# A change to a kernel

A Trainium2 kernel in Tile for eight cores. Each change is traced through the code before it is run; then its result is given, and at the end why.

## The inputs

From the reference program:

~~~python
kernel_name = 'mk_cond_resid_d2_seqx_r2_4a87ed'
_drawn_inputs = setup_float32
def setup_float32(seed: int=0):
    np.random.seed(seed)
    _w = jnp.asarray
    def _rec_inputs():
        import jax
        import jax.numpy as jnp
        _rk = jax.random.key(0)
        x = -0.000125 + 0.9999 * jax.random.normal(jax.random.fold_in(_rk, 1), (4, 1024, 512), jnp.float32)
        _lenS = 1024 - jax.random.randint(jax.random.fold_in(_rk, 7), (4,), 0, max(1, 1024 // 4) + 1, jnp.int32)
        _lenS2 = 1024 - jax.random.randint(jax.random.fold_in(_rk, 8), (4,), 0, max(1, 1024 // 4) + 1, jnp.int32)
        cond_1024 = 0.00513981 + 1.0024 * jax.random.normal(jax.random.fold_in(_rk, 11), (4, 512), jnp.float32)
        return (x, cond_1024)
    x, cond_1024 = _rec_inputs()
    def _L0_cond_setup():
        import jax, jax.numpy as jnp
        import numpy as np
        IN_FEATURES = 512
        OUT_FEATURES = 512
        BATCH = 32
        SEQ = 512
        EPS = 1e-08
        key = jax.random.key(0)
        k1, k2, k3 = jax.random.split(key, 3)
        Efou = jax.random.normal(k1, (BATCH, SEQ, IN_FEATURES), dtype=jnp.float32)
        y = jax.random.normal(k2, (BATCH, IN_FEATURES), dtype=jnp.float32)
        weight = jax.random.normal(k3, (IN_FEATURES, OUT_FEATURES), dtype=jnp.float32)
        return {'Efou': Efou, 'y': y, 'weight': weight}
    _L0_cond_all = _L0_cond_setup()
    _L0_cond_in = {k: v for k, v in _L0_cond_all.items() if k in ('weight',)}
    del _L0_cond_all
    def _L1_cond_setup():
        import jax, jax.numpy as jnp
        import numpy as np
        D, HS, HE, E, K = (512, 1024, 512, 8, 2)
        B, T = (4, 512)
        N_SHARED = 1
        key = jax.random.key(0)
        ks = jax.random.split(key, 9)
        g = lambda k, shape, s: jax.random.normal(k, shape, jnp.float32) * s
        return {'x': g(ks[0], (B, T, D), 1.0), 't_emb': g(ks[1], (B, D), 1.0), 'router_W': g(ks[2], (2 * D, E), 0.01), 'router_bias': jnp.zeros((E,), jnp.float32), 'w1': g(ks[3], (D, HS), 0.02), 'w3': g(ks[4], (D, HS), 0.02), 'w2': g(ks[5], (HS, D), 0.02), 'W1e': g(ks[6], (E, D, HE), 0.02), 'W2e': g(ks[7], (E, HE, D), 0.02)}
    _L1_cond_all = _L1_cond_setup()
    _L1_cond_in = {k: v for k, v in _L1_cond_all.items() if k in ('router_W', 'router_bias', 'w1', 'w3', 'w2', 'W1e', 'W2e')}
    del _L1_cond_all
    return {'x': x, 'cond_1024': cond_1024, 'L0_cond_weight': _L0_cond_in['weight'], 'L1_cond_router_W': _L1_cond_in['router_W'], 'L1_cond_router_bias': _L1_cond_in['router_bias'], 'L1_cond_w1': _L1_cond_in['w1'], 'L1_cond_w3': _L1_cond_in['w3'], 'L1_cond_w2': _L1_cond_in['w2'], 'L1_cond_W1e': _L1_cond_in['W1e'], 'L1_cond_W2e': _L1_cond_in['W2e']}
def setup_float32(seed=0):
    import zlib
    import numpy as np
    out = dict(_drawn_inputs(seed))
    spreads = {'L1_cond_router_bias': (0.0, 0.769)}
    factors = {'L1_cond_router_W': 19.985}
    for name, (base, spread) in spreads.items():
        noise = np.random.default_rng([zlib.crc32(name.encode()), seed]).standard_normal(out[name].shape)
        drawn = base * np.exp(spread * noise) if base else spread * noise
        out[name] = jnp.asarray(drawn.astype(out[name].dtype))
    for name, factor in factors.items():
        out[name] = (out[name] * factor).astype(out[name].dtype)
    return out
def setup_inputs():
    return {k: jnp.asarray(v).astype(jnp.bfloat16) for k, v in setup_float32(0).items()}
~~~

## The kernel

This version passes the check below.

~~~python
from contextlib import ExitStack
from concourse import bass, mybir
from concourse.libnrt import PhysicalAddress, get_dma_mask_from_physical, logical_to_physical_core_id
BF = mybir.dt.bfloat16
F32 = mybir.dt.float32
U32 = mybir.dt.uint32
I32 = mybir.dt.int32
ALU = mybir.AluOpType
ACTF = mybir.ActivationFunctionType
AX = mybir.AxisListType
T = 512
NT = 4
K = 4
MAXT = 15
BASET = 10
LATE = 7
NP = 8
def input_shard_spec():
    return {
        "x": (("core_a", "core_b"), "hbm", None),
        "cond_1024": (("core_a", "core_b"), None),
    }
def kernel(tc, ins, outs):
    nc = tc.nc
    V = nc.vector
    x, cond = ins["x"], ins["cond_1024"]
    out = outs[0]
    W0d, W1d, W2d = ins["L0_cond_weight"], ins["L1_cond_W1e"], ins["L1_cond_W2e"]
    xd = nc.dram_tensor("x2_rows", [T, 512], BF)
    yd = nc.dram_tensor("y_rows", [2 * T, 512], BF)
    with ExitStack() as es:
        C = es.enter_context(tc.sbuf_pool(name="const", bufs=1))
        W = es.enter_context(tc.sbuf_pool(name="work", bufs=2))
        S4 = es.enter_context(tc.sbuf_pool(name="silu", bufs=6))
        WR = es.enter_context(tc.sbuf_pool(name="w1ring", bufs=4))
        R = es.enter_context(tc.sbuf_pool(name="routed", bufs=3))
        PS = es.enter_context(tc.psum_pool(name="ps", bufs=2))
        PT = es.enter_context(tc.psum_pool(name="pt", bufs=2))
        PH = es.enter_context(tc.psum_pool(name="ph", bufs=2))
        PY = es.enter_context(tc.psum_pool(name="py", bufs=2))
        early = ExitStack()
        E = early.enter_context(tc.sbuf_pool(name="early", bufs=1))
        xn = E.tile([128, NT, 512], BF, name="xn")
        w0 = E.tile([128, K, 512], BF, name="w0")
        c4 = C.tile([4, 128], BF, name="c4")
        def load_w0(eng, j):
            eng.dma_start(out=w0[:, 2 * j:2 * j + 2, :],
                          in_=W0d[256 * j:256 * j + 256, :].rearrange("(k p) c -> p k c", p=128))
        nc.scalar.dma_start(out=c4[:], in_=cond[0, :].rearrange("(k p) -> k p", p=128))
        for j in range(2):
            nc.sync.dma_start(out=xn[:, 2 * j:2 * j + 2, :],
                              in_=x[0, 256 * j:256 * j + 256, :].rearrange("(i p) c -> p i c", p=128))
        load_w0(nc.scalar, 0)
        load_w0(nc.sync, 1)
        rw = C.tile([128, 8, 8], BF, name="rw")
        nc.sync.dma_start(out=rw[:], in_=ins["L1_cond_router_W"].rearrange("(k p) e -> p k e", p=128))
        rb = C.tile([128, 8], BF, name="rb")
        nc.sync.dma_start(out=rb[:], in_=ins["L1_cond_router_bias"][:].unsqueeze(0).to_broadcast([128, 8]))
        w1 = C.tile([128, K, 1024], BF, name="w1")
        w3 = C.tile([128, K, 1024], BF, name="w3")
        for j in range(2):
            c = slice(512 * j, 512 * j + 512)
            nc.sync.dma_start(out=w1[:, :, c], in_=ins["L1_cond_w1"][:, c].rearrange("(k p) c -> p k c", p=128))
            nc.sync.dma_start(out=w3[:, :, c], in_=ins["L1_cond_w3"][:, c].rearrange("(k p) c -> p k c", p=128))
        w2 = C.tile([128, 8, 512], BF, name="w2")
        nc.sync.dma_start(out=w2[:], in_=ins["L1_cond_w2"].rearrange("(k p) c -> p k c", p=128))
        ET = mybir.EngineType
        order = ExitStack()
        order.enter_context(tc.manual_schedule(engines={ET.PE, ET.DVE, ET.Activation, ET.Pool, ET.SP}))
        wz = C.tile([128, 512], BF, name="wz")
        V.memset(wz[:], 0.0)
        ones1 = C.tile([128, 1], BF, name="ones1")
        V.memset(ones1[:], 1.0)
        onesM = C.tile([128, 128], BF, name="onesM")
        V.memset(onesM[:], 1.0)
        mhalf = C.tile([128, K], F32, name="mhalf")
        V.memset(mhalf[:], -0.5)
        ident = C.tile([128, 128], BF, name="ident")
        nc.gpsimd.affine_select(out=ident[:], in_=onesM[:], pattern=[[1, 128]], compare_op=ALU.is_equal,
                                fill=0.0, base=0, channel_multiplier=-1)
        wu = PY.tile([128, 512], F32, name="py")
        for _ in range(6):
            nc.tensor.matmul(wu[:, :], wz[:, 0:128], wz[:, :], start=True, stop=True)
        dummy = C.tile([128, 1], F32, name="dummy")
        nc.scalar.activation(dummy[:], wz[:, 0:1], ACTF.Sigmoid)
        cps = PY.tile([128, K], BF, name="py")
        nc.tensor.transpose(cps[:, :], c4[:, :], ident[:4, :4])
        cT = C.tile([128, K], F32, name="cT")
        V.tensor_copy(cT[:], cps[:, :])
        ys = C.tile([128, K], F32, name="ys")
        V.tensor_scalar(out=ys[:], in0=cT[:], scalar1=float(512.0 ** -0.5), scalar2=None, op0=ALU.mult)
        xT = E.tile([128, K, T], BF, name="xT")
        we = E.tile([128, K, 512], BF, name="we")
        sq = E.tile([128, K, 512], BF, name="sq")
        tps = []
        for k in range(K):
            tp = (PT, PT, PS, PS)[k].tile([128, T], BF, name=("pt", "pt", "ps", "ps")[k])
            for i in range(NT):
                nc.tensor.transpose(tp[:, i * 128:(i + 1) * 128], xn[:, i, k * 128:(k + 1) * 128], ident[:])
            tps.append(tp)
        def make_we(k):
            V.tensor_scalar(out=we[:, k, :], in0=w0[:, k, :], scalar1=ys[:, k:k + 1], scalar2=None, op0=ALU.mult)
        V.tensor_copy(xT[:, 0, :], tps[0][:, :])
        nc.scalar.copy(xT[:, 1, :], tps[1][:, :])
        make_we(0)
        nc.scalar.activation(sq[:, 0, :], w0[:, 0, :], ACTF.Square, scale=ys[:, 0:1])
        V.tensor_copy(xT[:, 2, :], tps[2][:, :])
        nc.scalar.copy(xT[:, 3, :], tps[3][:, :])
        for k in range(1, K):
            make_we(k)
        nc.scalar.activation(sq[:, 2, :], w0[:, 2, :], ACTF.Square, scale=ys[:, 2:3])
        for k in (1, 3):
            V.tensor_tensor(out=sq[:, k, :], in0=we[:, k, :], in1=we[:, k, :], op=ALU.mult)
        cB = C.tile([128, K, 128], BF, name="cB")
        for k in range(K):
            nc.gpsimd.tensor_copy(cB[:, k, :], cT[:, k:k + 1].to_broadcast([128, 128]))
        ps4 = [P.tile([128, T], F32, name=n) for P, n in ((PT, "pt"), (PT, "pt"), (PH, "ph"), (PH, "ph"))]
        vps = PY.tile([128, K], F32, name="py")
        for k in range(K):
            for o in range(K):
                nc.tensor.matmul(ps4[o][:, :], we[:, k, o * 128:(o + 1) * 128], xT[:, k, :], start=k == 0, stop=k == K - 1)
            if k == 1:
                for o in range(K):
                    for j in range(K):
                        nc.tensor.matmul(vps[:, o:o + 1], sq[:, j, o * 128:(o + 1) * 128], ones1[:, :], start=j == 0, stop=j == K - 1)
        ve = C.tile([128, K], F32, name="ve")
        V.tensor_scalar(out=ve[:], in0=vps[:, :], scalar1=1e-8, scalar2=None, op0=ALU.add)
        d = C.tile([128, K], F32, name="d")
        nc.gpsimd.tensor_tensor(out=d[:], in0=ve[:], in1=mhalf[:], op=ALU.pow)
        def iota(name, shape, pattern, base=0, cm=0, dt=F32):
            t = C.tile(shape, dt, name=name)
            nc.gpsimd.iota(t[:], pattern=pattern, base=base, channel_multiplier=cm,
                           allow_small_or_imprecise_dtypes=True)
            return t
        iota8 = iota("iota8", [128, 8], [[1, 8]])
        iotaS = iota("iotaS", [128, 128], [[1, 128]], base=1, dt=BF)
        tneg = iota("tneg", [128, MAXT], [[-128, MAXT]], base=1)
        iotaT = iota("iotaT", [1, MAXT], [[1, MAXT]])
        iota512 = iota("iota512", [128, T], [[1, T]])
        thr = iota("thr", [128, 8, 4], [[0, 8], [128, 4]])
        MV = C.tile([128, NT, MAXT, 6], BF, name="MV")
        for j, step, base, cm in ((0, 0, 0, 1), (1, 128, 0, 0), (2, 0, 0, 0), (3, 0, 0, 1), (4, 128, -2048, 0)):
            nc.gpsimd.iota(MV[:, :, :, j:j + 1], pattern=[[step, NT], [0, MAXT], [0, 1]], base=base,
                           channel_multiplier=cm, allow_small_or_imprecise_dtypes=True)
        off = iota("off", [128, 2], [[2048, 2]])
        tri = C.tile([128, 128], BF, name="tri")
        nc.gpsimd.affine_select(out=tri[:], in_=onesM[:], pattern=[[1, 128]], compare_op=ALU.is_gt,
                                fill=0.0, base=0, channel_multiplier=-1)
        ut = C.tile([128, 8, 8], F32, name="ut")
        nc.gpsimd.memset(ut[:], 1.0)
        nc.gpsimd.affine_select(out=ut[:], in_=ut[:], pattern=[[1, 8], [-1, 8]], compare_op=ALU.is_ge,
                                fill=0.0, base=0, channel_multiplier=0)
        x2T = C.tile([128, K, T], BF, name="x2T")
        g = C.tile([128, 8, T], BF, name="g")
        sh = {}
        def shared_mm(h, w, pool, name, ks=range(K)):
            if (h, w) not in sh:
                sh[h, w] = pool.tile([128, T], F32, name=name)
            wt = w1 if w == 0 else w3
            for k in ks:
                nc.tensor.matmul(sh[h, w][:, :], wt[:, k, h * 128:(h + 1) * 128], x2T[:, k, :], start=k == 0, stop=k == K - 1)
        def shared_sig(h):
            sg = S4.tile([128, T], BF, name="sg")
            h1 = S4.tile([128, T], BF, name="h1")
            h3 = S4.tile([128, T], BF, name="h3")
            nc.scalar.activation(sg[:], sh[h, 0][:, :], ACTF.Sigmoid)
            nc.scalar.copy(h1[:], sh[h, 0][:, :])
            nc.scalar.copy(h3[:], sh[h, 1][:, :])
            def product():
                V.tensor_tensor(out=h1[:], in0=h1[:], in1=sg[:], op=ALU.mult)
                V.tensor_tensor(out=g[:, h, :], in0=h1[:], in1=h3[:], op=ALU.mult)
            return product
        def half(n):
            h, w = divmod(n, 2)
            shared_mm(h, w, PS, "ps")
            if w == 0:
                th = W.tile([128, T], F32, name="th")
                sl = W.tile([128, T], BF, name="slt")
                nc.scalar.activation(th[:], sh[h, 0][:, :], ACTF.Tanh, scale=0.5)
                V.scalar_tensor_tensor(out=sl[:], in0=th[:], scalar=1.0, in1=sh[h, 0][:, :], op0=ALU.add, op1=ALU.mult)
                sh[h, 2] = sl
            else:
                V.scalar_tensor_tensor(out=g[:, h, :], in0=sh[h, 1][:, :], scalar=0.5, in1=sh[h, 2][:], op0=ALU.mult, op1=ALU.mult)
        x2n = C.tile([128, NT, 512], BF, name="x2n")
        lp = PY.tile([128, NT, 8], F32, name="py")
        for i in range(NT):
            for k in range(K):
                nc.tensor.matmul(lp[:, i, :], cB[:, k, :], rw[:, 4 + k, :], start=i == 0 and k == 0, stop=False)
        tpn = {}
        def trans(i, ks=range(K)):
            if i not in tpn:
                tpn[i] = PT.tile([128, 512], BF, name="pt")
            for k in ks:
                nc.tensor.transpose(tpn[i][:, k * 128:(k + 1) * 128], x2T[:, k, i * 128:(i + 1) * 128], ident[:])
        for o in range(K):
            V.scalar_tensor_tensor(out=x2T[:, o, :], in0=ps4[o][:, :], scalar=d[:, o:o + 1], in1=xT[:, o, :],
                                   op0=ALU.mult, op1=ALU.add)
            for i in range(NT):
                nc.tensor.matmul(lp[:, i, :], x2T[:, o, i * 128:(i + 1) * 128], rw[:, o, :], start=False, stop=o == K - 1 and i == NT - 1)
            shared_mm(0, 0, PS, "ps", [o])
            shared_mm(0, 1, PS, "ps", [o])
        s = C.tile([128, NT, 8], F32, name="s")
        nc.scalar.activation(s[:], lp[:, :, :], ACTF.Sigmoid)
        trans(0)
        nc.scalar.copy(x2n[:, 0, :], tpn[0][:, :])
        trans(1)
        nc.scalar.copy(x2n[:, 1, :], tpn[1][:, :])
        shared_mm(1, 0, PH, "ph")
        mul = {0: shared_sig(0)}
        sel = C.tile([128, NT, 8], F32, name="sel")
        V.tensor_tensor(out=sel[:], in0=s[:], in1=rb[:].unsqueeze(1).to_broadcast([128, NT, 8]), op=ALU.add)
        m8 = C.tile([128, NT, 8], F32, name="m8")
        ix = C.tile([128, NT, 8], U32, name="ix")
        for i in range(NT):
            V.max(m8[:, i, :], sel[:, i, :])
        for i in range(NT):
            V.max_index(ix[:, i, :], m8[:, i, :], sel[:, i, :])
        OH = C.tile([128, 2, NT, 8], F32, name="OH")
        V.tensor_tensor(out=OH[:], in0=iota8[:].unsqueeze(1).unsqueeze(1).to_broadcast([128, 2, NT, 8]),
                        in1=ix[:, :, 0:2].rearrange("p i k -> p k i").unsqueeze(3).to_broadcast([128, 2, NT, 8]), op=ALU.is_equal)
        M = C.tile([128, NT, 8], BF, name="M")
        V.tensor_tensor(out=M[:], in0=OH[:, 0], in1=OH[:, 1], op=ALU.add)
        ct = PY.tile([128, 8], F32, name="py")
        rk = PY.tile([128, NT, 8], F32, name="py")
        for i in range(NT):
            nc.tensor.matmul(ct[:, :], onesM[:], M[:, i, :], start=i == 0, stop=i == NT - 1)
        for i in range(NT):
            nc.tensor.matmul(rk[:, i, :], tri[:], M[:, i, :], start=True, stop=i == 0)
            for j in range(i):
                nc.tensor.matmul(rk[:, i, :], onesM[:], M[:, j, :], start=False, stop=j == i - 1)
        trans(2)
        nc.scalar.copy(x2n[:, 2, :], tpn[2][:, :])
        trans(3)
        nc.scalar.copy(x2n[:, 3, :], tpn[3][:, :])
        for j in range(2):
            nc.sync.dma_start(out=xd[j * 256:j * 256 + 256, :].rearrange("(i p) c -> p i c", p=128),
                              in_=x2n[:, 2 * j:2 * j + 2, :])
        shared_mm(1, 1, PH, "ph")
        mul[1] = shared_sig(1)
        nv = C.tile([128, 2, 8], F32, name="nv")
        gt = C.tile([128, 8, 4], F32, name="gt")
        V.tensor_tensor(out=gt[:], in0=ct[:, :].unsqueeze(2).to_broadcast([128, 8, 4]), in1=thr[:], op=ALU.is_gt)
        V.tensor_scalar(out=nv[:, 1, :], in0=ct[:, :], scalar1=0.0, scalar2=None, op0=ALU.is_gt)
        V.reduce_sum(nv[:, 0, :], gt[:], axis=AX.X)
        cq = C.tile([128, 2, 8, 8], F32, name="cq")
        cum = C.tile([128, 2, 8], F32, name="cum")
        V.tensor_tensor(out=cq[:], in0=ut[:].unsqueeze(1).to_broadcast([128, 2, 8, 8]),
                        in1=nv[:].unsqueeze(2).to_broadcast([128, 2, 8, 8]), op=ALU.mult)
        V.reduce_sum(cum[:], cq[:], axis=AX.X)
        regx = C.tile([1, MAXT], I32, name="regx")
        la = C.tile([1, 2, MAXT, 8], F32, name="la")
        regs = C.tile([1, 16], I32, name="regs")
        rege = C.tile([1, 8], I32, name="rege")
        regn = C.tile([1, 2], I32, name="regn")
        le = C.tile([1, 8, 8], F32, name="le")
        V.tensor_tensor(out=le[:], in0=cum[0:1, 1, :].unsqueeze(1).to_broadcast([1, 8, 8]),
                        in1=iota8[0:1, :].unsqueeze(2).to_broadcast([1, 8, 8]), op=ALU.is_le)
        V.tensor_tensor(out=la[:, 0], in0=cum[0:1, 0, :].unsqueeze(1).to_broadcast([1, MAXT, 8]),
                        in1=iotaT[:].unsqueeze(2).to_broadcast([1, MAXT, 8]), op=ALU.is_le)
        excl = C.tile([128, 8], F32, name="excl")
        V.tensor_tensor(out=excl[:], in0=cum[:, 0, :], in1=nv[:, 0, :], op=ALU.subtract)
        lasta = C.tile([1, 1], F32, name="lasta")
        V.tensor_scalar(out=lasta[:], in0=cum[0:1, 1, 7:8], scalar1=-1.0, scalar2=None, op0=ALU.add)
        ea = C.tile([1, 8], F32, name="ea")
        V.reduce_sum(ea[:], le[:], axis=AX.X)
        spos = C.tile([128, NT, 8], F32, name="spos")
        V.scalar_tensor_tensor(out=spos[:], in0=excl[:].unsqueeze(1).to_broadcast([128, NT, 8]), scalar=128.0,
                               in1=rk[:, :, :], op0=ALU.mult, op1=ALU.add)
        V.tensor_scalar(out=rege[:], in0=ea[:], scalar1=7.0, scalar2=None, op0=ALU.min)
        sp2 = C.tile([128, 2, NT, 8], F32, name="sp2")
        V.tensor_tensor(out=sp2[:], in0=OH[:], in1=spos[:].unsqueeze(1).to_broadcast([128, 2, NT, 8]), op=ALU.mult)
        slot = C.tile([128, 2, NT], F32, name="slot")
        V.reduce_sum(slot[:], sp2[:], axis=AX.X)
        V.tensor_tensor(out=la[:, 1], in0=la[:, 0], in1=nv[0:1, 1, :].unsqueeze(1).to_broadcast([1, MAXT, 8]), op=ALU.mult)
        V.tensor_copy(regn[:], cum[0:1, :, 7])
        dp = C.tile([128, 2, NT, MAXT], F32, name="dp")
        V.tensor_tensor(out=dp[:], in0=slot[:].unsqueeze(3).to_broadcast([128, 2, NT, MAXT]),
                        in1=tneg[:].unsqueeze(1).unsqueeze(1).to_broadcast([128, 2, NT, MAXT]), op=ALU.add)
        at = C.tile([1, 2, MAXT], F32, name="at")
        V.reduce_sum(at[:], la[:], axis=AX.X)
        hh = C.tile([128, 2, NT, MAXT], F32, name="hh")
        V.scalar_tensor_tensor(out=hh[:], in0=dp[:], scalar=128.0, in1=dp[:], op0=ALU.is_le, op1=ALU.mult)
        V.tensor_scalar(out=regx[:], in0=at[:, 0], scalar1=7.0, scalar2=None, op0=ALU.min)
        V.tensor_scalar(out=regs[:, 0:MAXT], in0=at[:, 1], scalar1=lasta[:], scalar2=None, op0=ALU.min)
        q = C.tile([128, NT, MAXT], F32, name="q")
        V.tensor_tensor(out=q[:], in0=hh[:, 0], in1=hh[:, 1], op=ALU.max)
        V.tensor_scalar(out=MV[:, :, :, 5], in0=hh[:, 1], scalar1=0.0, scalar2=512.0, op0=ALU.is_gt, op1=ALU.mult)
        early.close()
        G = es.enter_context(tc.sbuf_pool(name="gathered", bufs=BASET))
        L = es.enter_context(tc.sbuf_pool(name="late", bufs=1))
        Ps, ips, idfs, xgs, dsts = {}, {}, {}, {}, {}
        def onehot(t):
            Ps[t] = R.tile([128, NT, 128], BF, name="P")
            for i in range(NT):
                V.tensor_scalar(out=Ps[t][:, i, :], in0=iotaS[:], scalar1=q[:, i, t:t + 1], scalar2=None, op0=ALU.is_equal)
        def inverse(t):
            ips[t] = PY.tile([128, 2, 3], F32, name="py")
            for i in range(NT):
                nc.tensor.matmul(ips[t][:, :, :], Ps[t][:, i, :], MV[:, i, t, :], start=i == 0, stop=i == NT - 1)
        def gather(t):
            idfs[t] = R.tile([128, 2], F32, name="idf")
            V.reduce_sum(idfs[t][:], ips[t][:, :, :], axis=AX.X)
            idx = G.tile([128, 2], I32, name="idx")
            V.tensor_tensor(out=idx[:], in0=idfs[t][:], in1=off[:], op=ALU.add)
            dsts[t] = idx
            xgs[t] = G.tile([128, 512], BF, name="xg")
            nc.gpsimd.indirect_dma_start(xgs[t][:], None, xd[:, :], bass.IndirectOffsetOnAxis(ap=idx[:, :1], axis=0))
        W2s = C.tile([128, 8, K, 512], BF, name="W2s")
        nact, W1t, puts, ylate, spread, zputs, lputs, dstl = [], {}, [], {}, {}, [], {}, {}
        bound = 2 * T - 1
        def behind(reg, t):
            ra = R.tile([1, 1], I32, name="ra")
            V.scalar_tensor_tensor(out=ra[:], in0=idfs[t][0:1, 0:1], scalar=0.0, in1=reg, op0=ALU.mult, op1=ALU.add)
            return ra[:]
        def fetch(dst, dram, src, **kw):
            ev = nc.sync.value_load(src, min_val=0, max_val=7)
            nc.sync.dma_start(out=dst, in_=dram[bass.ds(ev, 1)].rearrange("o (k p) c -> p (o k) c", p=128), **kw)
        def load_w1(t, after=None):
            W1t[t] = WR.tile([128, K, 512], BF, name="W1t")
            src = rege[0:1, 0:1] if t == 0 else regx[0:1, t:t + 1]
            fetch(W1t[t][:], W1d, src if after is None else behind(src, after))
        def load_w2(a, after=None):
            if a and not nact:
                nact.append(nc.sync.value_load(regn[0:1, 1:2]))
            src = rege[0:1, a:a + 1]
            fetch(W2s[:, a], W2d, src if after is None else behind(src, after), **({"cond": nact[0] > a} if a else {}))
        st = {}
        def transposed(src, name):
            tp = PT.tile([128, K, 128], BF, name="pt")
            for k in range(K):
                nc.tensor.transpose(tp[:, k, :], src[:, k * 128:(k + 1) * 128], ident[:])
            dst = R.tile([128, K, 128], BF, name=name)
            V.tensor_copy(dst[:], tp[:, :, :])
            return dst
        def stage_a(t):
            if t:
                v = nc.tensor.value_load(regs[0:1, t:t + 1], min_val=0, max_val=min(t, 7))
                st[t] = [W2s[:, bass.ds(v, 1)]]
            else:
                st[t] = [W2s[:, 0:1]]
            st[t].append(transposed(xgs[t], "xgT"))
        def stage_b(t):
            ph = PH.tile([128, K, 128], F32, name="ph")
            for h in range(K):
                for k in range(K):
                    nc.tensor.matmul(ph[:, h, :], W1t[t][:, k, h * 128:(h + 1) * 128], st[t][1][:, k, :],
                                     start=k == 0, stop=k == K - 1)
            he = R.tile([128, K, 128], BF, name="he")
            nc.scalar.activation(he[:], ph[:, :, :], ACTF.Gelu)
            st[t].append(he)
        def scatter(t, rows, at, apart):
            put = nc.gpsimd.indirect_dma_start(yd[:, :], bass.IndirectOffsetOnAxis(ap=at, axis=0), rows[:], None,
                                               bounds_check=bound, oob_is_err=False)
            for other in apart:
                tc.declare_no_dep(put.ins, other.ins, reason="the rows of two tiles are disjoint")
            return put
        def stage_d(t):
            py = PY.tile([128, 512], F32, name="py")
            for h in range(K):
                nc.tensor.matmul(py[:, :], st[t][2][:, h, :], st[t][0][:, :, h, :], start=h == 0, stop=h == K - 1)
            late = LATE <= t < BASET
            y = L.tile([128, 512], BF, name=f"y{t}") if late else R.tile([128, 512], BF, name="y")
            nc.scalar.copy(y[:], py[:, :])
            if late:
                ylate[t] = y
                lputs[t] = scatter(t, y, dstl[t][:], puts + list(lputs.values()))
            else:
                puts.append(scatter(t, y, dsts[t][:, 1:2], puts + zputs + list(lputs.values())))
        def steady(t, t0, t1):
            stage_b(t)
            if t > t0:
                stage_d(t - 1)
            if t + 2 < t1:
                stage_a(t + 2)
        def last_block(a, b):
            ps = []
            for wt in (w1, w3):
                p = PT.tile([128, b - a], F32, name="pt")
                for k in range(K):
                    nc.tensor.matmul(p[:, :], wt[:, k, 896:1024], x2T[:, k, a:b], start=k == 0, stop=k == K - 1)
                ps.append(p)
            th = W.tile([128, b - a], F32, name="th7")
            sl = W.tile([128, b - a], BF, name="sl7")
            nc.scalar.activation(th[:], ps[0][:, :], ACTF.Tanh, scale=0.5)
            V.scalar_tensor_tensor(out=sl[:], in0=th[:], scalar=1.0, in1=ps[0][:, :], op0=ALU.add, op1=ALU.mult)
            V.scalar_tensor_tensor(out=g[:, 7, a:b], in0=ps[1][:, :], scalar=0.5, in1=sl[:], op0=ALU.mult, op1=ALU.mult)
        nhalf = [12]
        def fill():
            half(nhalf[0])
            nhalf[0] += 1
        load_w1(0)
        load_w2(0)
        onehot(0)
        onehot(1)
        shared_mm(2, 0, PS, "ps")
        shared_mm(2, 1, PS, "ps")
        mul[2] = shared_sig(2)
        shared_mm(3, 0, PH, "ph")
        inverse(0)
        gather(0)
        onehot(2)
        load_w1(1, 0)
        shared_mm(3, 1, PH, "ph")
        mul[3] = shared_sig(3)
        inverse(1)
        gather(1)
        onehot(3)
        load_w2(1, 1)
        shared_mm(4, 0, PS, "ps")
        inverse(2)
        gather(2)
        onehot(4)
        load_w1(2, 2)
        shared_mm(4, 1, PS, "ps")
        mul[4] = shared_sig(4)
        inverse(3)
        gather(3)
        onehot(5)
        load_w2(2, 3)
        shared_mm(5, 0, PH, "ph")
        inverse(4)
        stage_a(0)
        gather(4)
        onehot(6)
        load_w1(3, 4)
        shared_mm(5, 1, PS, "ps")
        mul[5] = shared_sig(5)
        nc.scalar.activation(dummy[:], wz[:, 0:1], ACTF.Gelu)
        inverse(5)
        gather(5)
        onehot(7)
        load_w2(3, 5)
        stage_b(0)
        inverse(6)
        gather(6)
        stage_a(1)
        onehot(8)
        inverse(7)
        gather(7)
        onehot(9)
        fill()
        stage_b(1)
        inverse(8)
        gather(8)
        stage_a(2)
        for t in range(4, BASET):
            load_w1(t)
            if t < 8:
                load_w2(t)
        stage_d(0)
        inverse(9)
        gather(9)
        fill()
        for t in range(LATE, BASET):
            zputs.append(scatter(t, wz, dsts[t][:, 1:2], puts + zputs))
            early_tok = R.tile([128, 1], F32, name="early_tok")
            V.tensor_scalar(out=early_tok[:], in0=idfs[t][:, 0:1], scalar1=128.0 * (t - LATE + 1), scalar2=2048.0,
                            op0=ALU.is_lt, op1=ALU.mult)
            dstl[t] = C.tile([128, 1], I32, name=f"dstl{t}")
            V.scalar_tensor_tensor(out=dstl[t][:], in0=early_tok[:], scalar=2048.0, in1=idfs[t][:, 1:2], op0=ALU.add, op1=ALU.add)
        stage_b(2)
        stage_a(3)
        mul[0]()
        stage_d(1)
        gq = C.tile([128, 2, NT, 8], F32, name="gq")
        V.tensor_tensor(out=gq[:], in0=OH[:], in1=s[:].unsqueeze(1).to_broadcast([128, 2, NT, 8]), op=ALU.mult)
        ss = C.tile([128, 2, NT], F32, name="ss")
        V.reduce_sum(ss[:], gq[:], axis=AX.X)
        dn = C.tile([128, NT], F32, name="dn")
        V.tensor_tensor(out=dn[:], in0=ss[:, 0], in1=ss[:, 1], op=ALU.add)
        ok = C.tile([128, NT], F32, name="ok")
        V.tensor_scalar(out=ok[:], in0=dn[:], scalar1=1e-9, scalar2=None, op0=ALU.is_gt)
        hf = C.tile([128, NT], F32, name="hf")
        V.tensor_scalar(out=hf[:], in0=ok[:], scalar1=-0.5, scalar2=0.5, op0=ALU.mult, op1=ALU.add)
        rc = C.tile([128, NT], F32, name="rc")
        V.tensor_scalar(out=rc[:], in0=dn[:], scalar1=1e-9, scalar2=None, op0=ALU.add)
        V.reciprocal(rc[:], rc[:])
        V.tensor_tensor(out=rc[:], in0=rc[:], in1=ok[:], op=ALU.mult)
        gate = C.tile([128, 2, NT], F32, name="gate")
        V.tensor_tensor(out=gate[:], in0=ss[:], in1=rc[:].unsqueeze(1).to_broadcast([128, 2, NT]), op=ALU.mult)
        V.tensor_tensor(out=gate[:], in0=gate[:], in1=hf[:].unsqueeze(1).to_broadcast([128, 2, NT]), op=ALU.add)
        GL = C.tile([128, 2, NT, BASET - LATE], F32, name="GL")
        for k in range(2):
            V.scalar_tensor_tensor(out=GL[:, k], in0=hh[:, k, :, LATE:BASET], scalar=0.0,
                                   in1=gate[:, k].unsqueeze(2).to_broadcast([128, NT, BASET - LATE]), op0=ALU.is_gt, op1=ALU.mult)
        GS = C.tile([128, NT, BASET - LATE], BF, name="GS")
        V.tensor_tensor(out=GS[:], in0=GL[:, 0], in1=GL[:, 1], op=ALU.add)
        V.tensor_scalar(out=gate[:], in0=gate[:], scalar1=1.0 / 3.0, scalar2=None, op0=ALU.mult)
        stage_b(3)
        stage_a(4)
        mul[1]()
        stage_d(2)
        stage_a(5)
        for t in range(4, BASET):
            if t - 2 in mul:
                mul[t - 2]()
            steady(t, 0, BASET)
            if t == 6:
                ntv = nc.values_load(regn[0:1, 0:1])
            if t == 5:
                gsp = PT.tile([128, BASET - LATE], F32, name="pt")
                for u in range(LATE, BASET):
                    for i in range(NT):
                        nc.tensor.matmul(gsp[:, u - LATE:u - LATE + 1], Ps[u][:, i, :], GS[:, i, u - LATE:u - LATE + 1],
                                         start=i == 0, stop=i == NT - 1)
                gs = C.tile([128, BASET - LATE], F32, name="gs")
                V.tensor_copy(gs[:], gsp[:, :])
                for u in range(LATE, BASET):
                    spread[u] = L.tile([128, T], BF, name=f"spread{u}")
                    V.tensor_scalar(out=spread[u][:], in0=iota512[:], scalar1=idfs[u][:, 0:1],
                                    scalar2=gs[:, u - LATE:u - LATE + 1], op0=ALU.is_equal, op1=ALU.mult)
        last_block(0, 256)
        stage_d(BASET - 1)
        def extra(t0, t1):
            for t in range(t0, t1):
                load_w1(t)
                onehot(t)
                inverse(t)
                gather(t)
            stage_a(t0)
            stage_a(t0 + 1)
            for t in range(t0, t1):
                steady(t, t0, t1)
            stage_d(t1 - 1)
        with tc.If(ntv > BASET):
            extra(BASET, BASET + 2)
            with tc.If(ntv > BASET + 2):
                extra(BASET + 2, MAXT)
        mine = [C.tile([128, 256], BF, name=f"mine{j}") for j in range(NP)]
        every = [C.tile([128, 7, 256], BF, name=f"every{j}") for j in range(NP)]
        yc = []
        for i in range(NT):
            yc.append(L.tile([128, 2, 512], BF, name=f"yc{i}"))
            load = nc.sync.dma_start(out=yc[i][:], in_=yd[:, :].rearrange("(k i p) c -> i p k c", k=2, i=NT)[i])
            for t in range(LATE + i, BASET):
                tc.declare_no_dep(load.ins, lputs[t].ins, reason="the rows for these tokens stay out of this scatter")
        for j in range(NP):
            i, c = j // 2, slice(j % 2 * 256, j % 2 * 256 + 256)
            if j % 2 == 0 and i >= 2:
                last_block(i * 128, i * 128 + 128)
            p = (PS if i % 2 else PY).tile([128, 256], F32, name="ps" if i % 2 else "py")
            for h in range(7):
                nc.tensor.matmul(p[:, :], g[:, h, i * 128:(i + 1) * 128], w2[:, h, c], start=h == 0, stop=False)
            for u in range(LATE + i, BASET):
                nc.tensor.matmul(p[:, :], spread[u][:, i * 128:(i + 1) * 128], ylate[u][:, c], start=False, stop=False)
            nc.tensor.matmul(p[:, :], g[:, 7, i * 128:(i + 1) * 128], w2[:, 7, c], start=False, stop=True)
            if j % 2 == 0:
                pre = W.tile([128, 512], F32, name="pre")
                for k in range(2):
                    V.scalar_tensor_tensor(out=pre[:], in0=yc[i][:, k, :], scalar=gate[:, k, i:i + 1],
                                           in1=pre[:] if k else x2n[:, i, :], op0=ALU.mult, op1=ALU.add)
            V.scalar_tensor_tensor(out=mine[j][:], in0=p[:, :], scalar=1.0 / 3.0, in1=pre[:, c],
                                   op0=ALU.mult, op1=ALU.add)
        order.close()
        ov = out[:, :, :].flatten().rearrange("(r i p h c) -> i h p r c", r=8, i=NT, p=128, h=2)
        with tc.collective(replica_groups=[list(range(8))], shared_outs=[e[:] for e in every], sems=NP) as cc:
            for arm in tc.SwitchCoreId([mybir.EngineType.Pool], n=128):
                rank = arm.logical % 8
                root = logical_to_physical_core_id(arm.logical - rank, arm.node_id_4, trn_type="TRN2")
                if rank:
                    to = PhysicalAddress.from_phys(root, arm.node_id_4)
                    mask = get_dma_mask_from_physical(arm.pa.phys, root)
                    for j in range(NP):
                        cc.remote_dma(every[j][:, rank - 1, :], mine[j][:], remote_sem=cc.sems[j], pid=to.pnc,
                                      routing_id=to.rid, dma_engine_mask=mask)
                else:
                    cc.wait_entry_barrier(synchronizes=[])
                    inc = 0
                    for r in range(1, 8):
                        src = logical_to_physical_core_id(arm.logical + r, arm.node_id_4, trn_type="TRN2")
                        inc += bin(get_dma_mask_from_physical(src, root)).count("1")
                    for j in range(NP):
                        cc.wait_inc(cc.sems[j], inc, acquire=[every[j][:]])
        pid = nc.sync.partition_id()
        with tc.If(pid == 0):
            for j in range(NP):
                nc.sync.dma_start(out=ov[j // 2, j % 2, :, 0, :], in_=mine[j][:])
                nc.sync.dma_start(out=ov[j // 2, j % 2, :, 1:8, :], in_=every[j][:])
~~~

## The check

Each version is built for the chip and then run in the instruction-level simulator with its race detector on. The run must end, and the outputs must be finite and agree with the reference within bounds. A version can fail by a data race, a semaphore race, a deadlock, NaN or inf, wrong values, a read of memory that it has not written, or a refusal by the build. The simulator fills memory that was never written with NaN and refuses most reads of bytes that still belong to an earlier tile. Tile gives a tile its slot at its first write; tiles of one tag take their slots in the order in which the code first writes them, while other ready work may be reordered; a deadlock over slots is found when the kernel is built.

## Change 1, to the kernel above

~~~diff
--- before.py
+++ after.py
@@ -363,9 +363,10 @@
             nc.scalar.copy(y[:], py[:, :])
             if late:
                 ylate[t] = y
-                lputs[t] = scatter(t, y, dstl[t][:], puts + list(lputs.values()))
             else:
                 puts.append(scatter(t, y, dsts[t][:, 1:2], puts + zputs + list(lputs.values())))
+        def late_scatter(t):
+            lputs[t] = scatter(t, ylate[t], dstl[t][:], puts + list(lputs.values()))
         def steady(t, t0, t1):
             stage_b(t)
             if t > t0:
@@ -462,6 +463,11 @@
         stage_a(3)
         mul[0]()
         stage_d(1)
+        stage_b(3)
+        stage_a(4)
+        mul[1]()
+        stage_d(2)
+        stage_a(5)
         gq = C.tile([128, 2, NT, 8], F32, name="gq")
         V.tensor_tensor(out=gq[:], in0=OH[:], in1=s[:].unsqueeze(1).to_broadcast([128, 2, NT, 8]), op=ALU.mult)
         ss = C.tile([128, 2, NT], F32, name="ss")
@@ -486,12 +492,7 @@
         GS = C.tile([128, NT, BASET - LATE], BF, name="GS")
         V.tensor_tensor(out=GS[:], in0=GL[:, 0], in1=GL[:, 1], op=ALU.add)
         V.tensor_scalar(out=gate[:], in0=gate[:], scalar1=1.0 / 3.0, scalar2=None, op0=ALU.mult)
-        stage_b(3)
-        stage_a(4)
-        mul[1]()
-        stage_d(2)
-        stage_a(5)
-        for t in range(4, BASET):
+        for t in range(4, BASET - 1):
             if t - 2 in mul:
                 mul[t - 2]()
             steady(t, 0, BASET)
@@ -509,8 +510,7 @@
                     spread[u] = L.tile([128, T], BF, name=f"spread{u}")
                     V.tensor_scalar(out=spread[u][:], in0=iota512[:], scalar1=idfs[u][:, 0:1],
                                     scalar2=gs[:, u - LATE:u - LATE + 1], op0=ALU.is_equal, op1=ALU.mult)
-        last_block(0, 256)
-        stage_d(BASET - 1)
+        stage_b(BASET - 1)
         def extra(t0, t1):
             for t in range(t0, t1):
                 load_w1(t)
@@ -526,6 +526,12 @@
             extra(BASET, BASET + 2)
             with tc.If(ntv > BASET + 2):
                 extra(BASET + 2, MAXT)
+        late_scatter(LATE)
+        stage_d(BASET - 2)
+        late_scatter(BASET - 2)
+        last_block(0, 256)
+        stage_d(BASET - 1)
+        late_scatter(BASET - 1)
         mine = [C.tile([128, 256], BF, name=f"mine{j}") for j in range(NP)]
         every = [C.tile([128, 7, 256], BF, name=f"every{j}") for j in range(NP)]
         yc = []
~~~

### Trace

1. The hunks in order.
 - `stage_d` no longer scatters late tiles. New `late_scatter(t)` reads `ylate[t]` and `dstl[t]` and writes `yd`.
 - `stage_b(3)`, `stage_a(4)`, `mul[1]()`, `stage_d(2)`, `stage_a(5)` move ahead of the gate block (`gq` to `gate`).
 - The steady loop becomes `range(4, BASET - 1)`, that is t = 4..8.
 - `last_block(0, 256)` and `stage_d(BASET - 1)` before the If are replaced by `stage_b(BASET - 1)`.
 - After the If come `late_scatter(7)`, `stage_d(8)`, `late_scatter(8)`, `last_block(0, 256)`, `stage_d(9)`, `late_scatter(9)`.

2. Do the moved early stages need anything from the gate block? `stage_b(3)` reads `W1t[3]` and `st[3][1]`; `stage_d(2)` reads `he` 2, `W2s` and `dsts[2]`; `stage_a(4)` and `stage_a(5)` read `xgs` and `regs`. None of these comes from the gate block. `mul[1]()` reads its own sg/h1/h3 and writes `g`. `GS` is still written before its use at t == 5. This closes.

3. Loop by hand, BASET = 10. At t = 4: `stage_b(4)`, `stage_d(3)`, `stage_a(6)`. At t = 7: `stage_b(7)`, `stage_d(6)`, `stage_a(9)`. At t = 8: `mul` has keys 0..5, so there is no product; `stage_b(8)`, `stage_d(7)`, and 10 < 10 is false. `ntv` is still loaded at t = 6. `mul[5]` runs at t = 7. Then `stage_b(9)` uses `st[9]`, made at t = 7. Each of stages 0..9 is therefore built once, with `stage_d(8)` and `stage_d(9)` left for after the If.

4. Are the late scatters complete and ordered? `ylate[7]` is written by `stage_d(7)` at t = 8, `ylate[8]` and `ylate[9]` just before their scatters. Each precedes its use in the final matmuls. `lputs` is full before the `yc` loads name `lputs[t].ins`. Inside the If `lputs` is empty, so the extra puts carry no waiver against late ones there. The later `late_scatter` names all of `puts`, and rows of different tiles are disjoint. `zputs` are not waived against the late scatters, so that order stays tracked. No race appears here.

5. What stays live across the If? `he = R.tile([128, K, 128], BF, name="he")` sits in R with bufs = 3. `stage_b` writes it and `stage_d` reads it in `st[t][2][:, h, :]`. On entering `tc.If(ntv > BASET)`, `he` 8 and `he` 9 are written and both readers lie after the If. `he` 7 was read by `stage_d(7)` and its slot can be released. One slot of three remains.

6. Run `extra(10, 12)`. `stage_a(10)` and `stage_a(11)` write `xgT`; tiles 8 and 9 of that tag were read by `stage_b` already, so that tag has room. `steady(10, 10, 12)`: `stage_b(10)` takes the last free `he` slot; `t > t0` is false, so no `stage_d` runs. `steady(11, 10, 12)`: `stage_b(11)` comes first and asks for a slot for `he` 11. Live are `he` 8, 9 and 10, three of three.

7. Can any be released first? `he` 10 is read by `stage_d(10)`, written after `stage_b(11)` in the same `steady`, and the `manual_schedule` keeps that order on PE and Activation. `he` 8 is read by `stage_d(8)` and `he` 9 by `stage_d(9)`, both beyond the If, whose contents are scheduled as one unit and cannot interleave with outside instructions. So the Gelu of tile 11 waits for a release behind itself. The runtime value of `ntv` does not matter, since the body is scheduled at build.

8. Was this absent before? Formerly `stage_d(8)` ran at t = 9 and `stage_d(9)` before the If, so no `he` was live on entry; `he` 10 and 11 fitted. In the nested `extra(12, 15)`, at most two are live at once. The new carry of two is what tips the count to four.

9. Remaining tags. R `P`: its readers for 7..9 finish at t == 5, before `onehot(10)`. R `idf`: last reads of 7..9 are in the spreads and `dstl`, also earlier. L tiles are individually named, `y9` and `y8` only being first written later. PH holds 9 until its Gelu, then frees. PT and PY tiles are evacuated where written. No second blockage.

10. Forecast: the four-way demand on three `he` slots is certain on every schedule and is met while slots are given out, before any run. A slot deadlock found at build is expected; nothing in the scatter reordering precedes it.

Verdict before the run: it deadlocks (chance of passing: 4 in 100).

### Result

The version deadlocked.

~~~text
concourse.bass_interp.DeadlockException: Deadlock detected!
Tile he_1534 (needed by I-1426, BassTileConditionalBlock from kernel.py::525) is waiting for a slot of tag 'he' (without tag= or offset=, a tile's tag is its name) of pool 'routed' (bufs=3); only 2 of that tag's slots are held (by he_1398, he_1424), but this control-flow block can't start until as many are free as its body uses.
If the tiles on a line above must be live at the same time, raise bufs= for their tag or give some of them another tag.
Core 0, ins I-1799, InstRegisterMove from kernel.py::352 deadlocked waiting for instruction I-1426, BassTileConditionalBlock from kernel.py::525 to start in instruction I-1799
Core 0, ins I-1800, InstDMACopy from kernel.py::352 deadlocked waiting for instruction I-1799, InstRegisterMove from kernel.py::352 to start in instruction I-1800
Core 0, ins I-1802, InstMatmult from kernel.py::360 deadlocked waiting for instruction I-1426, BassTileConditionalBlock from kernel.py::525 to start in instruction I-1802
Core 0, ins I-1802, InstMatmult from kernel.py::360 deadlocked waiting for instruction I-1789, InstMatmult from kernel.py::360 to start in instruction I-1802
Core 0, ins I-1802, InstMatmult from kernel.py::360 deadlocked waiting for instruction I-1566, InstMatmult from kernel.py::360 to start in instruction I-1802
Core 0, ins I-1804, InstMatmult from kernel.py::360 deadlocked waiting for instruction I-156
~~~

## Trying a fix

Steps 5 to 7 found it: `he_1398` and `he_1424` are likely tiles 8 and 9, held in tag `he` (`bufs=3`). The refusal comes at block entry: one slot is free, while the body uses more. The carried pair needs slots outside that tag.

~~~diff
--- before.py
+++ after.py
@@ -346,5 +346,6 @@
                     nc.tensor.matmul(ph[:, h, :], W1t[t][:, k, h * 128:(h + 1) * 128], st[t][1][:, k, :],
                                      start=k == 0, stop=k == K - 1)
-            he = R.tile([128, K, 128], BF, name="he")
+            carried = BASET - 2 <= t < BASET
+            he = (S4 if carried else R).tile([128, K, 128], BF, name="sg" if carried else "he")
             nc.scalar.activation(he[:], ph[:, :, :], ACTF.Gelu)
             st[t].append(he)
~~~

No `he` slot is held when the block is entered, as before the change. Tiles 8 and 9 take `sg` slots of equal size, 1024 bytes per partition, whose first readers, `mul[0]` and `mul[1]`, precede them; the If uses no `sg`, and the space total is unchanged. The remaining risk is a fault the deadlock hid, such as the late scatters waived against puts inside the If, or registers carried across it. Chance of passing: 83 in 100.

The patched version passed the check.

The run confirms that holding the results of tiles 8 and 9 outside tag `he` lets the build finish and the check pass; the patched version was not run on a chip. The patch cures the fault for the check and gives up no part of the change. Tiles 8 and 9 now share `sg` slots, whose products are all written before them.

## Why change 1 failed

The deciding rule comes from the message: the control-flow block "can't start until as many are free as its body uses". The releases it waits for come from matmuls written after the block, and the `manual_schedule` keeps those behind it, so neither side can go first. Before the change, `stage_d(8)` ran in the steady loop and `stage_d(9)` before the If, so no `he` slot was held on entry.

On a chip. The build stops while the instructions are being ordered, so no program exists and nothing reaches a chip.

The trace in hindsight. The forecast of a deadlock was right, and the count in step 5 decided it.

Step 7 misplaces the stall: "the Gelu of tile 11 waits for a release behind itself". By the message, the whole conditional block waits before it starts, with two slots held. Likewise in step 6, "`stage_b(10)` takes the last free `he` slot" never happens. The two slots held on entry are as traced, but what counts beside them is what the body uses, not what it needs at one time.

The failing run stopped at the build, so it tested nothing of the scatter order in step 4. The patched version keeps that order and passed the check, which reported no fault in it.

To carry over. When a rotating tile is written before a `tc.If` and the fixed order keeps its readers behind it, add the slots of its tag held on entry by tiles that the body does not use to the tiles of that tag that the body uses (counted up to `bufs`) and compare with `bufs`, because the block can't start until that many of the tag's slots are free for its body.
